# A change to a kernel

A Trainium2 kernel in raw Bass. Each change is traced through the code before it is run; then its result is given, and at the end why.

## The inputs

From the reference program:

~~~python
kernel_name = 'mk_seq_preln_d2_jaxref_r4_b30a8e'
~~~

The reference program's inputs, by name, type and shape:

~~~text
L0_attn_X: float32 [8, 512, 256]
L0_attn_W_Q: float32 [256, 256]
L0_attn_W_K: float32 [256, 256]
L0_attn_W_V: float32 [256, 256]
L0_ffn_Wr: float32 [8, 256]
L0_ffn_br: float32 [8]
L0_ffn_W1: float32 [8, 1024, 256]
L0_ffn_b1: float32 [8, 1024]
L0_ffn_W2: float32 [8, 256, 1024]
L0_ffn_b2: float32 [8, 256]
L1_attn_Wqkv: float32 [768, 256]
L1_attn_Wo: float32 [256, 256]
L1_ffn_wqkv: float32 [2, 256, 1536]
L1_ffn_q_scale: float32 [2, 64]
L1_ffn_k_scale: float32 [2, 64]
L1_ffn_wo: float32 [2, 512, 256]
L1_ffn_ln_g: float32 [2, 256]
L1_ffn_ln_b: float32 [2, 256]
L1_ffn_w1: float32 [2, 256, 1364]
L1_ffn_b1: float32 [2, 1364]
L1_ffn_w2: float32 [2, 682, 256]
L1_ffn_b2: float32 [2, 256]
~~~

## The kernel

This version passes the check below. Parts that the changes do not touch are left out, as marked.

~~~python
from contextlib import ExitStack
import numpy as np
import concourse.bass as bass
from concourse import mybir
F32 = mybir.dt.float32
F32R = mybir.dt.float32r
BF16 = mybir.dt.bfloat16
I32 = mybir.dt.int32
U32 = mybir.dt.uint32
ALU = mybir.AluOpType
ACT = mybir.ActivationFunctionType
AX = mybir.AxisListType.X
P = 128
B, L, D = 8, 512, 256
NT = L // P
DC = D // P
NS = 2
# ... lines 18 to 27 left out
class Chain:
    def __init__(self, eng, sem):
        self.eng, self.sem, self.n = eng, sem, 0
    def mark(self, ins):
        self.n += 1
        ins.then_inc(self.sem, 1)
        return self.n
    def step(self, ins):
        self.eng.wait_ge(self.sem, self.mark(ins))
    def wait(self, n):
        self.eng.wait_ge(self.sem, n)
def tile_stats(dve, chain, parts, stats, t):
    for i, src in enumerate(parts(t)):
        last = chain.mark(dve.bn_stats(stats[:, t, 6 * i:6 * i + 6], src))
# ... lines 42 to 44 left out
        last = tile_stats(dve, chain, parts, stats, t)
# ... lines 46 to 48 left out
        last = chain.mark(dve.bn_aggr(mv[:, t, :], stats[:, t, 0:6 * n]))
# ... lines 50 to 54 left out
        for src, dst in zip(parts(t), out(t)):
            yield dve.tensor_scalar(dst, src, mv[:, t, 0:1], rstd[:, t:t + 1], ALU.subtract, ALU.mult)
def phase_attn0(nc, g):
    with ExitStack() as ctx:
        def sb(name, shape, dt=F32):
            return ctx.enter_context(nc.sbuf_tensor(f"a_{name}", shape, dt))
# ... lines 61 to 63 left out
        def sem(name):
            sems.append(ctx.enter_context(nc.semaphore(f"a_{name}", num=LOOP_SEMS + len(sems))))
            return sems[-1]
        def sem2(name):
            return [sem(f"{name}{s}") for s in range(NS)]
# ... lines 69 to 81 left out
        probs = stream("probs", [P, L])
        probsT = stream("probsT", [P, NT, P])
# ... lines 84 to 86 left out
        bank = [[ctx.enter_context(nc.psum_tensor(f"bank{s}{i}", [P, L], F32)) for i in range(4)]
                for s in range(NS)]
        consts_in = g.once("consts_in")
        x_moved = [g.once(f"x_moved{s}") for s in range(NS)]
        x_in = sem2("x_in")
        dve_chain, var_ready, rstd_ready = sem("dve_chain"), sem2("var_ready"), sem2("rstd_ready")
        xn_ready, xnT_psum, xnT_ready = sem2("xn_ready"), sem2("xnT_psum"), sem2("xnT_ready")
        qk_psum, qk_mults, qk_ready = sem2("qk_psum"), sem2("qk_mults"), sem2("qk_ready")
        v_psum, v_ready = sem2("v_psum"), sem2("v_ready")
        scores_ready, nmax_ready, probs_ready = sem2("scores_ready"), sem2("nmax_ready"), sem2("probs_ready")
        probsT_psum, probsT_ready = sem2("probsT_psum"), sem2("probsT_ready")
        o_psum, x1_ready = sem2("o_psum"), sem2("x1_ready")
        logits_psum, logits_read, kept = sem2("logits_psum"), sem2("logits_read"), sem2("kept")
# ... lines 100 to 104 left out
        with nc.Block() as block:
# ... lines 106 to 112 left out
            def _(act):
                for dst, src in CONSTS:
                    act.dma_start(dst[:], src).then_inc(consts_in, 16)
# ... lines 116 to 120 left out
        with nc.Fori(0, PAIRS) as pair:
            with nc.Block() as block:
# ... lines 123 to 138 left out
                def _(dve):
# ... lines 140 to 159 left out
                    def decayed(s, qt):
# ... lines 161 to 163 left out
                        dve.tensor_tensor(probsT[s][:].rearrange("p a b -> p (a b)"), bank[s][2][:],
# ... lines 165 to 217 left out
                def _(act):
                    def xnT_out(s, k):
                        for c in range(DC):
                            act.wait_ge(xnT_psum[s], 2 * k + c + 1)
                            act.activation(xnT[s][:, c, :], bank[s][c][:], ACT.Copy).then_inc(xnT_ready[s], 1)
                    for s in range(NS):
                        xnT_out(s, 0)
                    for s in range(NS):
                        for h in range(2):
                            act.wait_ge(v_psum[s], h + 1)
                            act.activation(v[s][:, 2 * h:2 * h + 2, :].rearrange("p a b -> p (a b)"), bank[s][h][:], ACT.Copy)\
                               .then_inc(v_ready[s], 1)
                    for qt in range(NT):
                        for s in range(NS):
# ... lines 232 to 234 left out
                            act.activation(probs[s][:], bank[s][qt % 2][:], ACT.Exp, bias=nmax[s][:, qt:qt + 1],
# ... lines 236 to 239 left out
                def _(pe):
                    def transposes(s, k):
                        for c in range(DC):
                            for t in range(NT):
                                if c == 0:
                                    pe.wait_ge(xn_ready[s], k * NT + t + 1)
                                last = pe.transpose(bank[s][c][:, t * P:(t + 1) * P], xn[s][:, t, c * P:(c + 1) * P], g.ident[:])
# ... lines 247 to 274 left out
                    def flip(s, qt):
                        pe.wait_ge(probs_ready[s], qt + 1)
                        if qt:
                            pe.wait_ge(probsT_ready[s], qt)
                        for kt in range(NT):
                            last = pe.transpose(bank[s][2][:, (NT - 1 - kt) * P:(NT - kt) * P],
                                                probs[s][:, kt * P:(kt + 1) * P], g.ident[:])
                        last.then_inc(probsT_psum[s], 1)
                    def output(s, qt):
# ... lines 284 to 286 left out
                        for kt in range(NT):
                            last = pe.matmul(bank[s][3][:, 0:D], probsT[s][:, NT - 1 - kt, :], v[s][:, kt, :],
# ... lines 289 to 297 left out
                    for qt in range(NT + 1):
                        for s in range(NS):
                            if qt < NT:
                                scores(s, qt)
                            if qt:
                                flip(s, qt - 1)
# ... lines 304 to 321 left out
class Shared:
    def __init__(self, nc, ctx):
        self.nc, self.ctx = nc, ctx
# ... lines 325 to 333 left out
    def once(self, name):
        return self.ctx.enter_context(self.nc.semaphore(name))
    def keep(self, name, shape, dt=F32):
        return self.ctx.enter_context(self.nc.sbuf_tensor(name, shape, dt))
# ... lines 338 to 340 left out
def phase_route(nc, g):
    TE = TILES * EXPERTS
    with ExitStack() as ctx:
        def sb(name, shape, dt=F32):
            return ctx.enter_context(nc.sbuf_tensor(f"m_{name}", shape, dt))
# ... lines 346 to 355 left out
        rank_psum = ctx.enter_context(nc.psum_tensor("rank_psum", [P, TE], F32))
        total_psum = ctx.enter_context(nc.psum_tensor("total_psum", [P, TE], F32))
# ... lines 358 to 422 left out
def phase_experts(nc, g):
    with ExitStack() as ctx:
        def sb(name, shape, dt=F32):
            return ctx.enter_context(nc.sbuf_tensor(f"m_{name}", shape, dt))
        sems = []
        def sem(name):
            sems.append(ctx.enter_context(nc.semaphore(f"m_{name}", num=LOOP_SEMS + len(sems))))
            return sems[-1]
# ... lines 431 to 444 left out
        xT_bank = [ctx.enter_context(nc.psum_tensor(f"xT_bank{i}", [P, 512], F32)) for i in range(2)]
        h_bank = [ctx.enter_context(nc.psum_tensor(f"h_bank{i}", [P, 4, P], F32)) for i in range(4)]
        y_bank = [ctx.enter_context(nc.psum_tensor(f"y_bank{i}", [P, 512], F32)) for i in range(2)]
        x_in = [sem(f"xs_in{i}") for i in range(XB)]
        xT_psum, xT_ready, w1_staged, w2_staged = sem("xT_psum"), sem("xT_ready"), sem("w1_staged"), sem("w2_staged")
        h_psum, h_done, y_psum, y_ready = sem("h_psum"), sem("h_done"), sem("y_psum"), sem("y_ready")
        h_split, h_ready, w2_split = sem("h_split"), sem("h_ready"), sem("w2_split")
        w2_rest = sem("w2_rest")
        y_out = [sem(f"y_out{i}") for i in range(2)]
        sem_range = range(sems[0].num, sems[-1].num + 1)
        N = PER_LOOP
        with nc.Fori(0, SLOT_LOOPS) as loop:
            with nc.Block() as block:
# ... lines 458 to 476 left out
                def _(dve):
# ... lines 478 to 490 left out
                    def rest_w2(j):
                        dve.wait_ge(w2_split, j + 1)
                        low_w2(dve, j, owner[j % 3], slice(FC // 2, FC)).then_inc(w2_rest, 1)
                    def low_units(j):
                        for h in range(2):
                            f = slice(4 * h, 4 * h + 4)
# ... lines 497 to 523 left out
                def _(pool):
                    for j in range(N):
                        e = pool.value_load(g.owner[0:1, bass.ds(loop * N + j, 1)], min_val=0, max_val=EXPERTS - 1)
                        pool.wait_ge(w2_split, j + 1)
                        low_w2(pool, j, e, slice(0, FC // 2)).then_inc(w2_staged, 1)
                @block.scalar
                def _(act):
                    def xT_out(j):
# ... lines 532 to 534 left out
                        act.activation(xsT[:, j % 2].rearrange("p c n -> p (c n)"), xT_bank[j % 2][:, 0:DC * P], ACT.Copy)\
                           .then_inc(xT_ready, 1)
                    def split(j):
                        if j:
                            act.wait_ge(y_psum, j)
                        for h in range(2):
                            f = slice(4 * h, 4 * h + 4)
                            act.wait_ge(h_done, 2 * j + h + 1)
                            act.activation(h_high[:, f, :], hT[:, j % 2, f, :], ACT.Copy).then_inc(h_split, 1)
# ... lines 544 to 560 left out
                def _(pe):
                    def flip(j):
                        pe.wait_ge(x_in[j % XB], 16 * (j // XB + 1))
                        if j >= 2:
                            pe.wait_ge(xT_ready, j - 1)
                        for c in range(DC):
                            last = pe.transpose(xT_bank[j % 2][:, c * P:(c + 1) * P], xs[:, j % XB, c * P:(c + 1) * P], g.ident[:])
                        last.then_inc(xT_psum, 1)
# ... lines 569 to 591 left out
                    flip(0)
                    for j in range(N + 1):
                        if j + 1 < N:
                            flip(j + 1)
# ... lines 596 to 604 left out
def phase_attn1(nc, g):
    with ExitStack() as ctx:
        def sb(name, shape, dt=F32):
            return ctx.enter_context(nc.sbuf_tensor(f"c_{name}", shape, dt))
# ... lines 609 to 611 left out
        def sem(name):
            sems.append(ctx.enter_context(nc.semaphore(f"c_{name}", num=LOOP_SEMS + len(sems))))
            return sems[-1]
        def sem2(name):
            return [sem(f"{name}{s}") for s in range(NS)]
        QK = 2 * D
        KEYS = NT * (NT + 1) // 2 * P
# ... lines 619 to 624 left out
        probsT = stream("cprobsT", [P, 2, 2, KEYS])
        early = [a[:].rearrange("p c i k -> p (c i k)") for a in probsT]
# ... lines 627 to 634 left out
        CHUNKS = H1 // 2
# ... lines 636 to 643 left out
        bank = [[ctx.enter_context(nc.psum_tensor(f"cbank{s}{i}", [P, L], F32)) for i in range(4)]
# ... lines 645 to 651 left out
        x_in, row_copied = sem2("cx_in"), sem2("row_copied")
        x2_ready, dve_chain, var_ready, rstd_ready = sem2("x2_ready"), sem("c_chain"), sem2("cvar"), sem2("crstd")
        xn_ready, xnT_psum, xnT_ready = sem2("cxn_ready"), sem2("cxnT_psum"), sem2("cxnT_ready")
        qk_psum, v_psum, v_ready = sem2("cqk_psum"), sem2("cv_psum"), sem2("cv_ready")
        turned, rotated, high_ready = sem2("turned"), sem2("rotated"), sem2("high_ready")
        q_split, k_split = sem2("q_split"), sem2("k_split")
        qkT_psum, qkT_ready = sem2("qkT_psum"), sem2("qkT_ready")
        scores_ready, nmax_ready, probs_ready = sem2("cscores"), sem2("cnmax_r"), sem2("cprobs_r")
        nmax_high, nmax_split, nmaxT_psum, nmaxT_ready = sem("nmax_high"), sem("nmax_split"), sem("nmaxT_psum"), sem("nmaxT_ready")
        nmax_rows = [sem2(f"nmax_rows{i}") for i in range(2)]
        turned_scores, banned_out, pv_done, o_ready = sem2("turned_scores"), sem2("banned_out"), sem("pv_done"), sem("o_ready")
        oT_psum, oT_ready, raw_ready, raw_psum = sem2("oT_psum"), sem2("oT_ready"), sem("raw_ready"), sem("raw_psum")
        wo_psum, x3_ready = sem2("wo_psum"), sem2("x3_ready")
# ... lines 665 to 671 left out
        units = [(c, qt, i, n) for c in range(CHUNKS) for qt, i, n in ((3, 0, 1), (3, 1, 1), (2, 0, 1), (2, 1, 1), (1, 0, 2), (0, 0, 2))]
        pieces = [(c, i, kts) for c in range(CHUNKS) for kts in ((0,), (1,), (3, 2)) for i in range(2)]
        UNITS = len(units)
        assert UNITS == len(pieces) == CHUNKS * PER_CHUNK
# ... lines 676 to 678 left out
        for u in range(UNITS + MAX_LAG):
            if u < UNITS:
# ... lines 681 to 691 left out
        with nc.Block() as block:
# ... lines 693 to 718 left out
            def _(dve):
                dve.tensor_copy(identr[:], g.ident[:]).then_inc(c_set, 1)
# ... lines 721 to 732 left out
        with nc.Fori(0, PAIRS) as pair:
            with nc.Block() as block:
# ... lines 735 to 755 left out
                def _(pool):
# ... lines 757 to 761 left out
                    def low_q(s, t):
                        pool.wait_ge(high_ready[s], 2 * t + 1)
                        src, high = cosed[s][:, 0:D].rearrange("p (h d) -> p h d", d=DH1), qhl[s][:, :, 0, :]
                        pool.tensor_tensor(qhl[s][:, :, 1, :], src, high.bitcast(F32), ALU.subtract).then_inc(q_split[s], 1)
# ... lines 766 to 778 left out
                    def split_maxima(c):
# ... lines 780 to 783 left out
                        src = nmax[:, c % 2].rearrange("p t s i -> p t (s i)")
                        high, low = (nmax_hl[:, c % 2, :, a:2 * NS * 2:2] for a in range(2))
                        pool.tensor_copy(high, src).then_inc(nmax_high, 1)
                        pool.wait_ge(nmax_high, c + 1)
                        pool.tensor_tensor(low, src, high.bitcast(F32), ALU.subtract).then_inc(nmax_split, 1)
                    def ban_keys(s, c, part):
                        pool.wait_ge(probs_ready[s], PER_CHUNK * c + 2 * (part + 1))
                        for kt in ((0,), (1,), (2, 3))[part]:
                            diagonal = probsT[s][:, c % 2, :, key_start[kt]:key_start[kt] + P]
                            pool.affine_select(diagonal, diagonal, [[0, 2], [1, P]], ALU.is_ge, 0.0, base=0, channel_multiplier=-1)\
                                .then_inc(banned_out[s], 1)
                    for u in range(UNITS + SCORE_LAG + 1):
# ... lines 796 to 799 left out
                        if j >= 1 and j % 2 and j < UNITS:
# ... lines 801 to 805 left out
                def _(dve):
# ... lines 807 to 814 left out
                    def turn(s, t):
# ... lines 816 to 823 left out
                        src, out = heads(bank[s][0][:]), heads(sined[s][:])
                        dve.tensor_tensor(heads(cosed[s][:]), src, rope[:, t, :, 0, :].unsqueeze(2).to_broadcast([P, 2, H1, DH1]),
                                          ALU.mult).then_inc(turned[s], 1)
                        for a in range(2):
                            dve.tensor_tensor(out[:, :, :, a::2], src[:, :, :, 1 - a::2],
                                              rope[:, t, :, 1, a::2].unsqueeze(2).to_broadcast([P, 2, H1, DH1 // 2]),
                                              ALU.mult).then_inc(turned[s], 1)
                    def parts(s, t):
# ... lines 832 to 838 left out
                        for dst, src in hi:
                            dve.tensor_copy(dst, src.unsqueeze(2).to_broadcast(twice)).then_inc(high_ready[s], 1)
                        dve.wait_ge(high_ready[s], 2 * (t + 1))
                        dve.tensor_tensor(khl[s][:, :, 3, :], k, khl[s][:, :, 0, :].bitcast(F32), ALU.subtract).then_inc(k_split[s], 1)
                    def row_max(s, u):
                        c, qt, i, n = units[u]
# ... lines 845 to 869 left out
                    for u in range(UNITS):
# ... lines 871 to 898 left out
                def _(act):
                    for s in range(NS):
                        for c in range(DC):
                            act.wait_ge(xnT_psum[s], c + 1)
                            act.activation(xnT[s][:, c, :], bank[s][c][:], ACT.Copy).then_inc(xnT_ready[s], 1)
                    def qkT_out(s, t, i):
                        act.wait_ge(qkT_psum[s], 4 * t + i + 1)
                        dst = (qT, kT)[i // 2][s]
                        act.activation(dst[:, 4 * (i % 2):4 * (i % 2) + 4, t * P:(t + 1) * P],
                                       bank[s][2 + i % 2][:].rearrange("p (a b) -> p a b", b=P), ACT.Copy).then_inc(qkT_ready[s], 1)
                    for i in range(len(turns) + LAG):
# ... lines 910 to 912 left out
                        if i < len(turns):
                            s, t = turns[i]
                            act.wait_ge(v_psum[s], t + 1)
                            act.activation(v[s][:, t, :, 0:DH1], bank[s][1][:, 0:D].rearrange("p (h d) -> p h d", d=DH1), ACT.Copy)\
                               .then_inc(v_ready[s], 1)
                    def maxima_out(c):
# ... lines 919 to 922 left out
                        act.activation(nmaxT[:, c % 2, :], score_place("maxima", c)[0:32, :].bitcast(F32R), ACT.Copy).then_inc(nmaxT_ready, 1)
                    def exps(s, j):
                        c, i, kts = pieces[j]
                        act.wait_ge(turned_scores[s], j + 1)
                        if j % PER_CHUNK == 0 and c >= 2:
                            act.wait_ge(pv_done, 3 * (c - 1))
                        k0, w = key_start[min(kts)], sum((NT - kt) * P for kt in kts)
                        act.activation(probsT[s][:, c % 2, i, k0:k0 + w], turned_place(j, s)[:, 0:w], ACT.Exp).then_inc(probs_ready[s], 1)
                    def raw_out(c):
                        act.wait_ge(pv_done, 3 * (c + 1))
                        act.activation(raw[:, c, :], sum_bank[:], ACT.Copy).then_inc(raw_ready, 1)
                    for u in range(UNITS + SCORE_LAG + 3):
                        if (u - MAX_LAG) % PER_CHUNK == PER_CHUNK - 1 and PER_CHUNK <= u - MAX_LAG + 1 <= UNITS:
# ... lines 936 to 939 left out
                        for s in range(NS):
                            if 0 <= j < UNITS:
                                exps(s, j)
                    for s in range(NS):
                        for c in range(DC):
                            act.wait_ge(oT_psum[s], c + 1)
                            act.activation(oT[s][:, c, :], bank[s][2 + c][:], ACT.Copy).then_inc(oT_ready[s], 1)
                @block.tensor
                def _(pe):
                    def transposes(s):
                        for c in range(DC):
                            for t in range(NT):
                                if c == 0:
                                    pe.wait_ge(xn_ready[s], t + 1)
                                last = pe.transpose(bank[s][c][:, t * P:(t + 1) * P], xn[s][:, t, c * P:(c + 1) * P], g.ident[:])
# ... lines 955 to 969 left out
                    def flip_qk(s, t, which):
                        pe.wait_ge((q_split, k_split)[which][s], t + 1)
                        for i in (2 * which, 2 * which + 1):
                            if 4 * t + i >= 2:
                                pe.wait_ge(qkT_ready[s], 4 * t + i - 1)
                            out = bank[s][2 + i % 2]
                            for a in range(4):
                                p = 4 * (i % 2) + a
                                src = (qhl, khl)[i // 2][s][:, 2 * p:2 * p + 2].rearrange("p h a d -> p (h a d)")
                                last = pe.transpose(out[:, a * P:(a + 1) * P].bitcast(F32R), src, identr[:])
# ... lines 980 to 988 left out
                    def scores(u):
                        c, qt, i0, n = units[u]
                        for s in range(NS):
                            if u == 0:
                                pe.wait_ge(qkT_ready[s], 4 * NT)
# ... lines 994 to 996 left out
                        for i in range(n):
                            for s in range(NS):
                                h = head(s, c, i0 + i)
                                r, p = slice(64 * (h % 2), 64 * (h % 2) + 64), h // 2
                                pe.matmul(score_place("scores", u, s)[:, i * 2 * P:i * 2 * P + wide], qT[s][r, p, qt * P:(qt + 1) * P],
                                          kT[s][r, p, 0:wide], start=True, stop=False)
                            for half in range(2):
                                for s in range(NS):
                                    h = head(s, c, i0 + i)
                                    r = slice(64 * (h % 2), 64 * (h % 2) + 64)
                                    at = i * 2 * P + qt * P
                                    last = pe.matmul(score_place("scores", u, s)[:, at:at + P], g.mask[r, 3 * half, :], g.mask[r, 3 * half + 2, :],
# ... lines 1009 to 1017 left out
                    def scores_turned(j):
# ... lines 1019 to 1025 left out
                        for kt in kts:
                            q0 = min(kt, NT - 2)
                            at = 2 * P if kt == NT - 1 else 0
                            for s in range(NS):
                                h = head(s, c, i)
                                r, p = slice(64 * (h % 2), 64 * (h % 2) + 64), h // 2
                                last = pe.matmul(turned_place(j, s)[:, at - (kt - q0) * P:at + (NT - kt) * P], kT[s][r, p, kt * P:(kt + 1) * P],
# ... lines 1033 to 1035 left out
                    def output(c, part):
# ... lines 1037 to 1040 left out
                        for kt in ((0,), (1,), (2, 3))[part]:
                            for i in range(2):
                                for s in range(NS):
                                    h = head(s, c, i)
                                    r, n = 32 * (2 * i + s), (NT - kt) * P
                                    last = pe.matmul(sum_bank[r:r + 32, kt * P:L], v[s][:, kt, h, :],
                                                     probsT[s][:, c % 2, i, key_start[kt]:key_start[kt] + n],
                                                     start=kt == 0, stop=kt == NT - 1, tile_position=(0, r))
                        last.then_inc(pv_done, 1)
# ... lines 1050 to 1057 left out
                    for u in range(UNITS + SCORE_LAG + 3):
                        if u < UNITS:
                            scores(u)
                        if (u - MAX_LAG) % PER_CHUNK == PER_CHUNK - 1 and PER_CHUNK <= u - MAX_LAG + 1 <= UNITS:
                            flip_maxima((u - MAX_LAG) // PER_CHUNK)
                        j = u - SCORE_LAG
                        if 0 <= j < UNITS:
                            scores_turned(j)
                        for part in range(3):
                            if j >= 3 and (j - 3 - 2 * part) % PER_CHUNK == 0 and 0 <= j - 3 - 2 * part < UNITS:
                                output((j - 3 - 2 * part) // PER_CHUNK, part)
                    pe.wait_ge(raw_ready, CHUNKS)
                    for k in range(2 * NT):
                        if k >= 4:
                            pe.wait_ge(o_ready, k - 3)
                        for i in range(4):
                            last = pe.transpose(end_bank[k % 4][:, i * P:(i + 1) * P], raw[:, 4 * (k % 2) + i, k // 2 * P:(k // 2 + 1) * P], g.ident[:])
                        last.then_inc(raw_psum, 1)
                    for s in range(NS):
                        pe.wait_ge(o_ready, 2 * NT)
                        for c in range(DC):
                            for t in range(NT):
                                last = pe.transpose(bank[s][2 + c][:, t * P:(t + 1) * P], o[:, t, s, 4 * c:4 * c + 4, :].rearrange("p c d -> p (c d)"), g.ident[:])
                            last.then_inc(oT_psum[s], 1)
                        pe.wait_ge(oT_ready[s], DC)
# ... lines 1083 to 1099 left out
H2, DH2 = 8, 64
INNER = H2 * DH2
HP2 = H2 // 2
HID = 682
UC = (HID + P - 1) // P
def phase_layer(nc, g, layer):
    final = layer == 1
    with ExitStack() as ctx:
        def sb(name, shape, dt=F32):
            return ctx.enter_context(nc.sbuf_tensor(f"l{layer}_{name}", shape, dt))
        def stream(name, shape, dt=F32):
            return [sb(f"{name}{s}", shape, dt) for s in range(NS)]
        def paired(name, shape, other, other_shape):
# ... lines 1113 to 1115 left out
            return first, nc.alloc_sbuf_tensor_at(f"l{layer}_{other}", other_shape, F32R, offset=offset)
# ... lines 1117 to 1119 left out
        def sem(name):
            sems.append(ctx.enter_context(nc.semaphore(f"l{layer}_{name}", num=LOOP_SEMS + len(sems))))
            return sems[-1]
        def sem2(name):
            return [sem(f"{name}{s}") for s in range(NS)]
# ... lines 1125 to 1134 left out
        scales = sb("scales", [P, 2, DH2])
        scaled = sb("scaled", [P, NT, 4, DH2])
# ... lines 1137 to 1146 left out
        probsT = [f[:, HP2:UC, :].rearrange("p a (b n) -> p a b n", n=P) for f in flipped]
        kT = stream("kT", [P, HP2, L])
        v = stream("v", [P, NT, INNER])
        gate = [a[:, 0:2, :] for a in v]
        hn = [a[:, 2:NT, :].rearrange("p a (b n) -> p (a b) n", n=D) for a in v]
        probs = stream("probs", [P, 3, 2, 2 * P])
        y = [a[:, 0:2].rearrange("p a b n -> p (a b) n") for a in probs]
        rot = [[work[s][:, 1, :], probs[s][:, 0:2].rearrange("p a b c -> p (a b c)")] for s in range(NS)]
        oT, part = paired_streams("oT", [P, HP2, L], "part", [P, DC, L + 1])
        stats, mv = stream("stats", [P, NT, 12]), stream("mv", [P, NT, 2])
# ... lines 1157 to 1163 stand in the diff
        stored, first_in = [g.once(f"stored{layer}{s}") for s in range(NS)], g.once(f"first_in{layer}")
        y_in, yT_psum, yT_ready, yT_split = sem2("y_in"), sem2("yT_psum"), sem2("yT_ready"), sem2("yT_split")
        affine, hT_high, u_done, u_high = sem2("affine"), sem2("hT_high"), sem2("u_done"), sem2("u_high")
        qkv_psum, squared, v_ready, summed = sem2("qkv_psum"), sem2("squared"), sem2("v_ready"), sem2("summed")
        rooted, inv_ready, turned, added = sem2("rooted"), sem2("inv_ready"), sem2("turned"), sem2("added")
        q_rotated, k_rotated = sem2("q_rotated"), sem2("k_rotated")
# ... lines 1170 to 1176 stand in the diff
        ag_psum, gate_ready, u_ready = sem2("ag_psum"), sem2("gate_ready"), sem2("u_ready")
        w2_psum, y2_ready, x_in, xadded = sem2("w2_psum"), sem2("y2_ready"), sem2("x_in"), sem2("xadded")
        sem_range = range(sems[0].num, sems[-1].num + 1)
        assert len(sem_range) == len(sems)
        units = [[(cp, w, r ^ s) for cp in range(HP2 // 2) for w in range(NT) for r in range(2)] for s in range(NS)]
        turns = [(s, t) for t in range(NT) for s in range(NS)]
        LAG = 3
        LEAD = 3
        chunks = [(0, c) for c in range(LEAD)] + [turn for c in range(UC - LEAD) for turn in ((1, c), (0, c + LEAD))] +\
# ... lines 1186 to 1194 left out
        SPLIT_SRC = [g.w1d[layer].rearrange("(c p) n -> p c n", p=P),
                     g.w2d[layer][0:WHOLE].rearrange("(c p) n -> p c n", p=P), g.w2d[layer][WHOLE:HID]]
        LOADS = [(wqkv_raw[:], g.wqkv[layer].rearrange("(c p) n -> p c n", p=P)), (rope, g.rope2),
                 (scales[:, 0, :], g.qs[layer].partition_broadcast(P)), (scales[:, 1, :], g.ks[layer].partition_broadcast(P))]
        LATE = [(lng[:, 0, :], g.lng[layer]), (lng[:, 1, :], g.lnb[layer]), (b1[:], g.b1l[layer]),
                 (b2[:], g.b2l[layer].partition_broadcast(P)), (wo[:], g.wo[layer].rearrange("(c p) n -> p c n", p=P))]
        LATE_ALL = 16 * (len(halves) + len(LATE))
        with nc.Block() as block:
            @block.sync
            def _(sp):
                for dst, src in LOADS:
                    sp.dma_start(dst, src).then_inc(w_in, 16)
                for s in range(NS):
                    sp.dma_start(came[s][:], g.y_d[layer][s].rearrange("(t p) n -> p t n", p=P)).then_inc(first_in, 16)
                sp.wait_ge(w_set, NS)
                for s in range(NS):
                    sp.dma_start(g.y_d[layer][B + s].rearrange("(p a) n -> p (a n)", p=DH2), kT[s][0:DH2].rearrange("p a b -> p (a b)"))\
                      .then_inc(stored[s], 16)
                for (raw, _, _), src in zip(halves, SPLIT_SRC):
                    sp.dma_start(raw, src).then_inc(late_in, 16)
                for dst, src in LATE:
                    sp.dma_start(dst, src).then_inc(late_in, 16)
# ... lines 1217 to 1220 left out
            def _(dve):
# ... lines 1222 to 1225 left out
                for i in range(2):
                    dve.tensor_tensor(scaled[:, :, 2 * i, :], rope[:, :, 2 * i, :],
                                      scales[:, i, :].unsqueeze(1).to_broadcast([P, NT, DH2]), ALU.mult).then_inc(w_set, 1)
                    for a in range(2):
                        h = DH2 // 2
# ... lines 1231 to 1237 left out
            def _(act):
                act.wait_ge(w_in, 16 * len(LOADS))
                act.activation(wqkv[1][:], wqkv_raw[:], ACT.Copy).then_inc(w_high, 1)
        with nc.Block() as block:
            def heads(a):
                return a.rearrange("p (h d) -> p h d", d=DH2)
            def normalise(eng, s, t, i):
                space = heads(rot[s][t % 2][:, i * INNER:(i + 1) * INNER])
                return eng.tensor_tensor(space, space, inv[s][:, i * H2:(i + 1) * H2].unsqueeze(2).to_broadcast([P, H2, DH2]), ALU.mult)
            @block.sync
            def _(sp):
                for pair in range(PAIRS):
                    for s in range(NS):
                        sp.wait_ge(y1_ready[s], pair * NT + NT)
                        if pair + 1 < PAIRS:
                            sp.dma_start(came[s][:], g.y_d[layer][pair * NS + (NS + s)].rearrange("(t p) n -> p t n", p=P)).then_inc(y_in[s], 16)
# ... lines 1254 to 1257 left out
                    dst = g.out if final else g.y_d[layer + 1]
# ... lines 1259 to 1262 left out
            def _(pool):
                for pair in range(PAIRS):
                    def add(s, t, j):
                        cols = slice(j * INNER, (j + 1) * INNER)
# ... lines 1267 to 1278 left out
                    def scale_probs(s, u):
                        n = (1 + min(units[s][u][1], 1)) * P
                        pool.wait_ge(rinv_ready[s], pair * UNITS + u + 1)
                        for h in range(2):
                            pool.tensor_scalar(probs[s][:, u % 3, h, 0:n], probs[s][:, u % 3, h, 0:n], rinv[s][:, u, h:h + 1], 1.0, ALU.mult, ALU.mult)\
                                .then_inc(normed[s], 1)
# ... lines 1285 to 1293 left out
                    for u in range(UNITS):
# ... lines 1295 to 1312 left out
            def _(dve):
# ... lines 1314 to 1321 left out
                for pair in range(PAIRS):
# ... lines 1323 to 1327 left out
                    def turn(s, t):
# ... lines 1329 to 1334 left out
                        h, rot_t = DH2 // 2, rot[s][t % 2]
                        for i in range(2):
                            src = heads(bank[s][i][:])
                            dst, dst2 = (heads(a[:, i * INNER:(i + 1) * INNER]) for a in (rot_t, rot2[s]))
                            dve.wait_ge(squared[s], pair * (2 * NT) + 2 * t + i + 1)
                            dve.tensor_tensor(dst, src, scaled[:, t, 2 * i:2 * i + 1, :].to_broadcast([P, H2, DH2]), ALU.mult).then_inc(turned[s], 1)
                            for a in range(2):
                                dve.tensor_tensor(dst2[:, :, a * h:(a + 1) * h], src[:, :, (1 - a) * h:(2 - a) * h],
# ... lines 1343 to 1349 left out
                    def row_max(s, u):
                        w = units[s][u][1]
                        dve.wait_ge(scores_ready[s], pair * UNITS + u + 1)
                        S = bank[s][u % 2][:].rearrange("p (h k) -> p h k", h=2)
                        dve.tensor_reduce(nmax[s][:, u, :], S[:, :, 0:(1 + min(w, 1)) * P], AX, ALU.max, negate=True).then_inc(nmax_ready[s], 1)
                    def invert_sums(s, u):
                        dve.wait_ge(probs_ready[s], pair * (2 * UNITS) + 2 * (u + 1))
                        dve.reciprocal(rinv[s][:, u, :], rsum[s][:, u, :]).then_inc(rinv_ready[s], 1)
                    if pair == 0:
                        for s in range(NS):
                            low_parts(s, 0)
                    for i in range(len(turns) + 1):
                        if i < len(turns):
                            turn(*turns[i])
                        if i:
                            s, t = turns[i - 1]
                            invert(s, t)
                            dve.wait_ge(added[s], pair * (2 * NT) + 2 * t + 1)
                            dve.wait_ge(inv_ready[s], pair * NT + t + 1)
# ... lines 1369 to 1381 stand in the diff
                    def parts(s):
                        late = bank[s][2][:].rearrange("p (t n) -> p t n", t=NT)
                        return lambda t: [y[s][:, t, 0:P], late[:, t, :]]
                    def measure(s):
                        dve.wait_ge(y1_ready[s], pair * NT + NT)
                        dve.wait_ge(shifted[s], pair + 1)
                        row_stats(dve, chain, var_ready[s], parts(s), stats[s], mv[s], ve[s])
                    def norm(s):
                        for ins in normalised_rows(dve, rstd_ready[s], pair + 1, parts(s), mv[s], rstd[s],
                                                   lambda t: [hn[s][:, t, 0:P], hn[s][:, t, P:D]]):
# ... lines 1392 to 1442 left out
            def _(act):
                def rows_out(s, pair):
                    for c in range(DC):
                        act.wait_ge(yT_psum[s], pair * DC + c + 1)
                        act.activation(yT[s][:, c, c:L + c], bank[s][2 + c][:, 0:L], ACT.Copy).then_inc(yT_ready[s], 1)
                for pair in range(PAIRS):
# ... lines 1449 to 1451 left out
                    def qT_out(s, t):
                        act.wait_ge(qkT_psum[s], pair * (2 * NT) + 2 * t + 1)
                        act.activation(qT[s][:, :, t * P:(t + 1) * P], bank[s][3][:].rearrange("p (a b) -> p a b", b=P), ACT.Copy)\
                           .then_inc(qkT_ready[s], 1)
                    def kT_out(s, t):
                        act.wait_ge(qkT_psum[s], pair * (2 * NT) + 2 * t + 2)
                        src = bank[s][kT_bank(t)][:].rearrange("p (a b) -> p a b", b=P)
                        act.activation(kT[s][:, :, t * P:(t + 1) * P], src, ACT.Copy).then_inc(qkT_ready[s], 1)
# ... lines 1460 to 1467 left out
                    for i in range(len(turns) + LAG):
# ... lines 1469 to 1479 left out
                            square_root(*turns[i - 1])
                        if before:
                            kT_out(*before)
                        if now:
                            s, t = now
                            act.wait_ge(qkv_psum[s], pair * (3 * NT) + 3 * (t + 1))
                            act.activation(v[s][:, t, :], bank[s][2][:], ACT.Copy).then_inc(v_ready[s], 1)
                    def exps(s, u):
                        w = units[s][u][1]
# ... lines 1489 to 1507 stand in the diff
                        act.activation(oT[s][:, 2 * cp:2 * cp + 2, w * P:(w + 1) * P], bank[s][3][:, 0:2 * P].rearrange("p (a b) -> p a b", b=P),
                                       ACT.Copy).then_inc(oT_ready[s], 1)
                    for u in range(UNITS + 3):
                        for s in range(NS):
# ... lines 1512 to 1518 stand in the diff
                    def high_rows(s):
                        for c in range(DC):
                            act.wait_ge(affine[s], pair * DC + c + 1)
                            act.activation(part[s][:, c, 1:L + 1], hT[s][:, c, 1:L + 1], ACT.Copy).then_inc(hT_high[s], 1)
                    def high(s, c):
                        r = rows(c)
                        act.wait_ge(u_done[s], pair * UC + c + 1)
                        act.activation(u_high_part[s][0:r, c, :], uT[s][0:r, c, :], ACT.Copy).then_inc(u_high[s], 1)
                    act.wait_ge(late_in, LATE_ALL)
# ... lines 1528 to 1545 left out
            def _(pe):
                def flip_rows(s, pair):
                    if pair:
                        pe.wait_ge(y_in[s], pair * 16)
                    for c in range(DC):
                        for t in range(NT):
                            last = pe.transpose(bank[s][2 + c][:, t * P:(t + 1) * P], came[s][:, t, c * P:(c + 1) * P], g.ident[:])
                        last.then_inc(yT_psum[s], 1)
                for pair in range(PAIRS):
# ... lines 1555 to 1574 left out
                    def flip_qk(s, t, i):
# ... lines 1576 to 1578 left out
                        elif 2 * t + i >= 1:
                            pe.wait_ge(qkT_ready[s], pair * (2 * NT) + 2 * t + i)
                        for a in range(HP2):
                            last = pe.transpose(bank[s][kT_bank(t) if i else 3][:, a * P:(a + 1) * P], rot[s][t % 2][:, i * INNER + a * P:i * INNER + (a + 1) * P], g.ident[:])
                        last.then_inc(qkT_psum[s], 1)
                    def scores(u, streams=range(NS)):
                        for s in streams:
                            if u == 0:
                                pe.wait_ge(qkT_ready[s], pair * (2 * NT) + 2)
                                pe.wait_ge(turned[s], pair * (6 * NT) + 6 * NT)
                            if u == 2:
                                pe.wait_ge(qkT_ready[s], pair * (2 * NT) + 2 * NT)
                            if u >= 2:
                                pe.wait_ge(probs_ready[s], pair * (2 * UNITS) + 2 * (u - 1))
                        for h in range(2):
                            for s in streams:
                                cp, w, half = units[s][u]
                                k0, n = (w - 1, 2) if w else (0, 1)
                                r, p = slice(DH2 * half, DH2 * (half + 1)), 2 * cp + h
                                pe.matmul(bank[s][u % 2][:, 2 * P * h:2 * P * h + n * P], qT[s][r, p, w * P:(w + 1) * P],
                                          kT[s][r, p, k0 * P:(k0 + n) * P], start=True, stop=False)
                            for part in range(2):
                                for s in streams:
                                    cp, w, half = units[s][u]
                                    n = 2 if w else 1
                                    r = slice(DH2 * half, DH2 * (half + 1))
                                    last = pe.matmul(bank[s][u % 2][:, 2 * P * h:2 * P * h + n * P], g.mask[r, 3 * part, :],
                                                     g.mask[r, 3 * part + 3 - n:3 * part + 3, :].rearrange("p a b -> p (a b)"),
# ... lines 1607 to 1623 stand in the diff
                            if u and u % 2 == 0:
                                pe.wait_ge(oT_ready[s], pair * (UNITS // 2) + u // 2)
                        cp, w, _ = units[0][u]
                        k0, n = (w - 1, 2) if w else (0, 1)
                        for h in range(2):
                            for k in range(n):
                                for s in range(NS):
                                    half = units[s][u][2]
                                    head = (2 * (2 * cp + h) + half) * DH2
                                    last = pe.matmul(bank[s][3][DH2 * half:DH2 * (half + 1), h * P:(h + 1) * P], v[s][:, k0 + k, head:head + DH2],
                                                     probsT[s][:, u % 2, 2 * h + k, :], start=k == 0, stop=k == n - 1, tile_position=(0, DH2 * half))
                                    if h == 1 and k == n - 1:
                                        last.then_inc(pv_done[s], 1)
# ... lines 1637 to 1647 left out
                            for u in range(2):
                                scores(u, [i - (len(turns) + LAG - NS)])
                        for j in range(3):
                            if i < len(turns):
                                project(*turns[i], j)
                            if i >= LAG and j < 2:
                                flip_qk(*turns[i - LAG], j)
                    for u in range(UNITS + 3):
                        if 2 <= u < UNITS:
# ... lines 1657 to 1665 stand in the diff
                        if t >= 2:
                            pe.wait_ge(y1_ready[s], pair * NT + t - 1)
                        for c in range(HP2):
                            last = pe.matmul(bank[s][t % 2][:, 0:D], oT[s][:, c, t * P:(t + 1) * P], wo[:, c, :], start=c == 0, stop=c == HP2 - 1)
                        last.then_inc(wo_psum[s], 1)
                    def shift(s):
                        pe.wait_ge(y1_ready[s], pair * NT + NT)
                        late = bank[s][2][:].rearrange("p (t n) -> p t n", t=NT)
                        pe.matmul(late, g.shift[:, 0, :], y[s][:, :, P:D], start=True, stop=False)
                        pe.matmul(late[:, 1:NT, :], g.shift[:, 1, :], y[s][:, 0:NT - 1, P:D], start=False, stop=True).then_inc(shifted[s], 1)
                    def flip_hn(s):
                        for c in range(DC):
                            for t in range(NT):
                                pe.wait_ge(hn_ready[s], pair * (2 * NT) + 2 * (t + 1))
                                last = pe.transpose(bank[s][c][:, t * P:(t + 1) * P], hn[s][:, t, c * P:(c + 1) * P], g.ident[:])
# ... lines 1681 to 1715 left out
def shape_tables():
# ... lines 1717 to 1726 left out
    t["ident"] = np.eye(P, dtype=f)
# ... lines 1728 to 1762 left out
def build(nc, g):
    with g.ctx:
        g.ident, g.shift = g.keep("ident", [P, P]), g.keep("shift", [P, 2, P])
# ... lines 1766 to 1774 left out
        with nc.sbuf_tensor("mask_f32", [P, 6, P], F32) as mask_f32, nc.Block() as block:
            @block.sync
            def _(sp):
                for dst, src in [(g.ident, g.ident_d), (g.shift, g.shift_d), (mask_f32, g.mask_d)]:
                    sp.dma_start(dst[:], src).then_inc(tables_in, 16)
# ... lines 1780 to 1784 left out
        with ExitStack() as experts:
            def sb(name, shape, dt=F32):
                return experts.enter_context(nc.sbuf_tensor(name, shape, dt))
# ... lines 1788 to 1791 left out
            with nc.sbuf_tensor("zrow", [P, ZEROED * D], F32) as zrow:
# ... lines 1793 to 1798 left out
        for layer in range(2):
            phase_layer(nc, g, layer)
def kernel(**inputs):
# ... lines 1802 to 1810 left out
    laid_out = {
# ... lines 1812 to 1822 left out
        "ident_d": tables["ident"], "shift_d": tables["shift"], "mask_d": tables["mask"],
# ... lines 1824 to 1837 left out
~~~

## The check

Each version is built for the chip and then run in the instruction-level simulator with its race detector on. The run must end, and the outputs must be finite and agree with the reference within bounds. A version can fail by a data race, a semaphore race, a deadlock, NaN or inf, wrong values, a read of memory that it has not written, or a refusal by the build. The simulator fills memory that was never written with NaN and refuses most reads of bytes that still belong to an earlier tile.

## Change 1, to the kernel above

~~~diff
--- before.py
+++ after.py
@@ -1157,7 +1157,8 @@
         ve, rstd = stream("ve", [P, NT]), stream("rstd", [P, NT])
         UNITS = HP2 * NT
         nmax, rsum, rinv = stream("nmax", [P, UNITS, 2]), stream("rsum", [P, UNITS, 2]), stream("rinv", [P, UNITS, 2])
-        bank = [[ctx.enter_context(nc.psum_tensor(f"l{layer}_bank{s}{i}", [P, L], F32)) for i in range(4)]
+        turned_banks = ctx.enter_context(nc.psum_tensor(f"l{layer}_turned", [P, NS, L], F32))
+        bank = [[turned_banks[:, s, :] if i == 2 else ctx.enter_context(nc.psum_tensor(f"l{layer}_bank{s}{i}", [P, L], F32)) for i in range(4)]
                 for s in range(NS)]
         w_in, w_set, w_high = g.once(f"w_in{layer}"), g.once(f"w_set{layer}"), g.once(f"w_high{layer}")
         late_in, late_high, late_split = (g.once(f"{n}{layer}") for n in ("late_in", "late_high", "late_split"))
@@ -1170,7 +1171,7 @@
         qkT_psum, qkT_ready = sem2("qkT_psum"), sem2("qkT_ready")
         scores_ready, nmax_ready, probs_ready, normed = sem2("scores"), sem2("nmax_r"), sem2("probs_r"), sem2("normed")
         rinv_ready = sem2("rinv_ready")
-        pT_psum, pT_ready, pv_done, oT_ready = sem2("pT_psum"), sem2("pT_ready"), sem2("pv_done"), sem2("oT_ready")
+        pT_psum, pT_ready, pv_done, oT_ready = sem("pT_psum"), sem2("pT_ready"), sem2("pv_done"), sem2("oT_ready")
         wo_psum, y1_ready, shifted = sem2("wo_psum"), sem2("y1_ready"), sem2("shifted")
         chain_sem, var_ready, rstd_ready, hn_ready = sem("chain"), sem2("var"), sem2("rstd_r"), sem2("hn_ready")
         biased, hT_psum, hT_ready = sem2("biased"), sem2("hT_psum"), sem2("hT_ready")
@@ -1369,13 +1370,22 @@
                             normalise(dve, s, t, 0).then_inc(q_rotated[s], 1)
                         if i < len(turns):
                             norms(*turns[i])
-                    for u in range(UNITS + 1):
-                        for s in range(NS):
-                            if u:
+                    def pT_out(s, u):
+                        dve.wait_ge(pT_psum, pair * UNITS + u + 1)
+                        if u >= 2:
+                            dve.wait_ge(pv_done[s], pair * UNITS + u - 1)
+                        blocks = slice(0, 4) if units[s][u][1] else slice(0, 4, 2)
+                        src = turned_banks[:].rearrange("p a (s b q) -> p s b a q", s=NS, q=DH2)[:, s, blocks]
+                        dve.tensor_copy(probsT[s][:, u % 2, blocks, :].rearrange("p b (a q) -> p b a q", a=2), src).then_inc(pT_ready[s], 1)
+                    for u in range(UNITS + 2):
+                        for s in range(NS):
+                            if 0 < u <= UNITS:
                                 invert_sums(s, u - 1)
                         for s in range(NS):
                             if u < UNITS:
                                 row_max(s, u)
+                        if u >= 2:
+                            pT_out(1, u - 2)
                     def residual(s, t):
                         dve.wait_ge(wo_psum[s], pair * NT + t + 1)
                         dve.tensor_tensor(y[s][:, t, :], bank[s][t % 2][:, 0:D], came[s][:, t, :], ALU.add).then_inc(y1_ready[s], 1)
@@ -1489,19 +1499,17 @@
                         n = (1 + min(w, 1)) * P
                         act.wait_ge(nmax_ready[s], pair * UNITS + u + 1)
                         if u >= 3:
-                            act.wait_ge(pT_psum[s], pair * UNITS + u - 2)
+                            act.wait_ge(pT_psum, pair * UNITS + u - 2)
                         for h in range(2):
                             act.activation(probs[s][:, u % 3, h, 0:n], bank[s][u % 2][:, 2 * P * h:2 * P * h + n], ACT.Exp,
                                            bias=nmax[s][:, u, h:h + 1], accum_out=rsum[s][:, u, h:h + 1]).then_inc(probs_ready[s], 1)
                     def pT_out(s, u):
-                        act.wait_ge(pT_psum[s], pair * UNITS + u + 1)
+                        act.wait_ge(pT_psum, pair * UNITS + u + 1)
                         if u >= 2:
                             act.wait_ge(pv_done[s], pair * UNITS + u - 1)
-                        if units[s][u][1]:
-                            act.activation(probsT[s][:, u % 2].rearrange("p a b -> p (a b)"), bank[s][2][:], ACT.Copy).then_inc(pT_ready[s], 1)
-                        else:
-                            act.activation(probsT[s][:, u % 2, 0:4:2, :], bank[s][2][:].rearrange("p (a b) -> p a b", b=P)[:, 0:4:2, :], ACT.Copy)\
-                               .then_inc(pT_ready[s], 1)
+                        blocks = slice(0, 4) if units[s][u][1] else slice(0, 4, 2)
+                        src = turned_banks[:].rearrange("p a (s b q) -> p s b a q", s=NS, q=DH2)[:, s, blocks]
+                        act.activation(probsT[s][:, u % 2, blocks, :].rearrange("p b (a q) -> p b a q", a=2), src, ACT.Copy).then_inc(pT_ready[s], 1)
                     def oT_out(s, i):
                         cp, w = i // NT, i % NT
                         act.wait_ge(pv_done[s], pair * UNITS + 2 * (i + 1))
@@ -1512,7 +1520,7 @@
                             if u < UNITS:
                                 exps(s, u)
                         for s in range(NS):
-                            if 2 <= u < UNITS + 2:
+                            if s == 0 and 2 <= u < UNITS + 2:
                                 pT_out(s, u - 2)
                             if u >= 3 and u % 2 == 0:
                                 oT_out(s, (u - 3) // 2)
@@ -1607,17 +1615,21 @@
                                                      start=False, stop=part == 1)
                                     if h == 1 and part == 1:
                                         last.then_inc(scores_ready[s], 1)
-                    def flip(s, u):
-                        w = units[s][u][1]
-                        if u == 0:
-                            pe.wait_ge(qkT_ready[s], pair * (2 * NT) + 2 * NT)
-                        pe.wait_ge(normed[s], pair * (2 * UNITS) + 2 * (u + 1))
-                        if u:
-                            pe.wait_ge(pT_ready[s], pair * UNITS + u)
-                        for h in range(2):
-                            for k in range(1 + min(w, 1)):
-                                last = pe.transpose(bank[s][2][:, (2 * h + k) * P:(2 * h + k + 1) * P], probs[s][:, u % 3, h, k * P:(k + 1) * P], g.ident[:])
-                        last.then_inc(pT_psum[s], 1)
+                    def flip(u):
+                        for s in range(NS):
+                            if u == 0:
+                                pe.wait_ge(qkT_ready[s], pair * (2 * NT) + 2 * NT)
+                            pe.wait_ge(normed[s], pair * (2 * UNITS) + 2 * (u + 1))
+                            if u:
+                                pe.wait_ge(pT_ready[s], pair * UNITS + u)
+                        for s in range(NS):
+                            for h in range(2):
+                                for k in range(1 + min(units[s][u][1], 1)):
+                                    at = (4 * s + 2 * h + k) * DH2
+                                    for a in range(2):
+                                        r = slice(DH2 * a, DH2 * (a + 1))
+                                        last = pe.transpose(turned_banks[:, a, at:at + DH2], probs[s][r, u % 3, h, k * P:(k + 1) * P], g.ident[r, r])
+                        last.then_inc(pT_psum, 1)
                     def output(u):
                         for s in range(NS):
                             pe.wait_ge(pT_ready[s], pair * UNITS + u + 1)
@@ -1657,9 +1669,8 @@
                             scores(u)
                         if u >= 3:
                             output(u - 3)
-                        for s in range(NS):
-                            if 2 <= u < UNITS + 2:
-                                flip(s, u - 2)
+                        if 2 <= u < UNITS + 2:
+                            flip(u - 2)
                     def attended(s, t):
                         if t == 0:
                             pe.wait_ge(oT_ready[s], pair * (UNITS // 2) + UNITS // 2)
~~~

### Trace

1. The hunks, in order.
- Hunk 1: new PSUM tensor `turned_banks` [P, NS, L] fp32; `bank[s][2]` becomes `turned_banks[:, s, :]`.
- Hunk 2: `pT_psum` goes from one semaphore per stream to a single one.
- Hunk 3: VectorE gains `pT_out`, called as `pT_out(1, u - 2)`; its loop runs to `UNITS + 2`. It reads `turned_banks`, writes `probsT[1]`, increments `pT_ready[1]`.
- Hunk 4: ScalarE `exps` and `pT_out` wait on the single `pT_psum`; `pT_out` reads a strided view of `turned_banks`.
- Hunk 5: ScalarE calls `pT_out` for `s == 0` only.
- Hunk 6: `flip(u)` handles both streams, with 64-row transposes into `turned_banks[:, a, at:at + DH2]`, one increment of `pT_psum`.
- Hunk 7: the PE loop calls `flip(u - 2)` once per trip.

2. Space and shape. `turned_banks` holds 2 × 512 × 4 B = 4096 B per partition, two banks, call them T0 = `[:, 0, :]` and T1 = `[:, 1, :]`. With six other banks the total is 8, as before. `bank[s][2]` is still a full [P, 512] bank per stream for its other users.

3. Constants. `UNITS = HP2 * NT` = 16; `units[s]` has 2 × 4 × 2 = 16 entries, which agrees. `w` is the same for both streams at a given u; only `r ^ s` differs. u = 0, 1, 8, 9 have w = 0.

4. Layout written by `flip`. `at = (4 * s + 2 * h + k) * DH2`: stream 0 gives columns 0, 64, 128, 192; stream 1 gives 256, 320, 384, 448, ending at 512. The input `probs[s][r, u % 3, h, k * P:(k + 1) * P]` is [64, 128], the output is [128, 64], and `g.ident[r, r]` is [64, 64] on the same partitions as the input. Queries 0..63 (a = 0) land in T0, queries 64..127 (a = 1) in T1. Row tile 0 writes only T0 and row tile 64 only T1, so the two row tiles never share a bank. Each bank now holds both streams, over all 128 partitions.

5. Layout read. `rearrange("p a (s b q) -> p s b a q", s=NS, q=DH2)` gives b = 512 / (2 × 64) = 4, column = 256 s + 64 b + q, which equals `at` for b = 2h + k. The destination `"p b (a q) -> p b a q"` puts query 64 a + q in block b. For w = 0, k = 0 only, so blocks 0 and 2 are written and `slice(0, 4, 2)` reads blocks 0 and 2. The values match the old layout, and no column is read that this flip did not write. Both operands have three free dims; PSUM is a legal source for ScalarE and VectorE.

6. Counts of `pT_psum`. One increment per `flip`, 16 per pair. `pT_out(s, u)` waits for `pair * 16 + u + 1`: 1 at u = 0, 9 at u = 8, 16 at u = 15, each met by `flip(u)`. `exps(s, u)` waits for `u - 2`, that is `flip(u - 3)`, the last reader of slot `u % 3` of `probs`. The increment sits on the last transpose; the Trainium skill, "TensorE: Matmul & The Clock Gate", states that matmuls finish in program order even across tiles, so that one increment covers all of them.

7. Does the next flip overwrite unread columns? `flip(u)` waits `pT_ready[s] >= pair * UNITS + u` for both s before the first transpose. `pT_ready[0]` is now raised only by ScalarE and `pT_ready[1]` only by VectorE, 16 each per pair (VectorE trips u = 2..17 give units 0..15). Both reads of unit u − 1 have finished when `flip(u)` begins. `probsT[s][:, u % 2]` is guarded on both engines by `pv_done[s] >= u - 1`, that is `output(u - 2)`. This closes.

8. Is there a cycle? VectorE trip u: `invert_sums(u - 1)`, `row_max(u)`, `pT_out(1, u - 2)`. PE trip u: `scores(u)`, `output(u - 3)`, `flip(u - 2)`.
- Trip 2: `flip(0)` needs `normed` 2, from `invert_sums(0)` in VectorE trip 1. `pT_out(1, 0)` then proceeds.
- Trip 3: `scores(3)` needs `probs_ready` 4, from `exps(1)`. `output(0)` needs `pT_ready[1]` 1, from VectorE trip 2, whose `row_max(2)` needs only `scores(2)`. `flip(1)` needs `invert_sums(1)`, also trip 2.
- Trip 9: `pT_out(1, 7)` needs `flip(7)` (PE trip 9) and `pv_done` 6 (`output(5)`, PE trip 8); neither depends on VectorE trip 10.
- Trip 17: `pT_out(1, 15)` needs `flip(15)`; `output(15)` follows in PE trip 18.
The call of `scale_probs` on GpSimd stands in lines 1295 to 1312, which are left out. Among the printed waits every one points backwards, so no hang appears.

9. Do the two readers meet in a bank? ScalarE, in its trip 2, runs `act.wait_ge(pT_psum, pair * UNITS + u + 1)` with value 1, then reads T0[:, 0:64], T0[:, 128:192], T1[:, 0:64], T1[:, 128:192]. VectorE, in its trip 2, runs `dve.wait_ge(pT_psum, pair * UNITS + u + 1)` with the same value 1, then reads T0[:, 256:320], T0[:, 384:448] and the same columns of T1. Both cover partitions 0..127, so all four quadrants of both banks.
Waits before the ScalarE copy: `nmax_ready` for `exps(s, 2)`, raised by `row_max(s, 2)`, which precedes the VectorE copy in its queue and so says nothing of its end. Waits before the VectorE copy: `probs_ready` for `exps(s, 1)` and `scores_ready`, both earlier than the ScalarE copy. Neither engine waits on the other's `pT_ready`; only PE does. The same holds at u = 8 (both released at 9) and u = 15 (both at 16), where w > 0 at u = 15 makes each read 256 columns per bank.
The Trainium skill, "PSUM — Partial Sum Buffer", states that a ScalarE read and a VectorE read of one bank and quadrant collide even at disjoint columns, and that PSUM has to be guarded by bank and quadrant rather than by address. The two copies are released by one increment and nothing orders them: a PSUM bank conflict, sixteen times per pair, in both layers. Before the change each bank had one reader, ScalarE, at this point.

10. Entry into the loop. `flip(0)` now writes T0 and T1 together, the old `bank[0][2]` and `bank[1][2]`. It waits `qkT_ready[s] >= 8` for both streams first, and `normed[s]`, which follows `exps(s, 0)`, itself behind the ScalarE copies of `bank[s][2]` into `v[s]` on a FIFO queue. Earlier readers are done.

11. Exit. `shift(s)` writes all of `bank[s][2]` after `y1_ready[s]`; on PE it follows `output(15)`, which waited `pT_ready[s] >= 16` for both s. Both copies of unit 15 have ended, so the later users of T0 and T1 are ordered.

12. Neighbours and removed waits. The VectorE copy sits between `row_max` and the next `invert_sums`, which share no operand with it. The three waits of the old `flip(s, u)` all survive in `flip(u)`. Stream 1's `pT_out` waits moved to VectorE unchanged. `oT_out(1, ...)` keeps its own `pv_done` wait, and the earlier bytes under `probsT[1]` are behind the same `pT_psum` wait as before.

13. Weighing. Shapes, indices, counts and the wait graph hold, so neither wrong values from layout nor a hang follows from the printed lines. The 64-row transposes meet the tile-position rule and keep row tiles in separate banks, so a build refusal is possible only through builder behaviour not printed. The fault that stands is step 9: ScalarE's `pT_out(0, 0)` and VectorE's `pT_out(1, 0)` read the same two banks with no ordering between them, first at `pT_psum` = 1 in pair 0 of layer 0. The lack of ordering holds on every schedule. The remaining doubt is whether the detector counts two reads at disjoint columns, which the Trainium skill does not say. The forecast is a failure by PSUM bank conflict.

Verdict before the run: it fails with a data race (chance of passing: 30 in 100).

### Result

The version failed with a data race.

~~~text
PsumBankConflict: PSUM bank conflict (core 0): Activation READ(l0_turned) and the earlier DVE READ(l0_turned) both use PSUM bank 0, partitions 0-31, and nothing orders them: the earlier instruction is DVE instruction #1730 and engine Activation is only synchronized with DVE instructions through #1729.
Prior Instruction I-6575 : DVE TensorCopy wait:S[l0_pT_psum]>=1 out=[dt.float32@l0_flipped1_set+2048:[[3072, 128], [256, 2], [1, 128]]] in=[dt.float32@l0_turned_set+256:[[1024, 128], [128, 2], [512, 2], [1, 64]]]  update:S[l0_pT_ready1]++1
Current Instruction I-8477 : ACT Activation wait:S[l0_pT_psum]>=1 out=[dt.float32@l0_flipped0_set+2048:[[3072, 128], [256, 2], [1, 128]]] in=[dt.float32@l0_turned_set:[[1024, 128], [128, 2], [512, 2], [1, 64]], 0, 1, 0] func=ActivationFunctionType.Copy  update:S[l0_pT_ready0]++1
~~~

## Trying a fix

Step 9 found this fault. The message's Activation and DVE reads are `pT_out(0, 0)` and `pT_out(1, 0)`, both released at `l0_pT_psum` >= 1; DVE instruction #1730 is the unordered VectorE copy. VectorE must await `pT_ready[0]`, since only `s == 1` runs there.

~~~diff
--- before.py
+++ after.py
@@ -1373,4 +1373,5 @@
                     def pT_out(s, u):
                         dve.wait_ge(pT_psum, pair * UNITS + u + 1)
+                        dve.wait_ge(pT_ready[0], pair * UNITS + u + 1)
                         if u >= 2:
                             dve.wait_ge(pv_done[s], pair * UNITS + u - 1)
~~~

VectorE now starts after ScalarE's copy of unit u; `flip(u + 1)` waits for both copies, so the next ScalarE read follows VectorE's. No cycle appears: before its copy ScalarE needs only `row_max(s, u + 2)`, earlier in VectorE's queue, and older PE work. The next increment of `pT_ready[0]` follows the new wait through that flip. A second fault in left-out lines or in the 64-row transposes remains possible, but looks less likely than a pass. Chance of passing: 85 in 100.

The patched version passed the check.

The run confirms that `pT_ready[0]` orders the two copies; the patched version was not run on a chip. It cures the fault: both copies stay on their engines, but those of one unit no longer overlap. "VectorE must await `pT_ready[0]`" is too strong: a ScalarE wait for `pT_ready[1]` is another place. The argument that no cycle appears rests in part on left-out lines: the PE work includes `flip(u)`, which waits for `normed`, raised by GpSimd's `scale_probs`, whose call is not printed.

## Why change 1 failed

The deciding rule comes from the Trainium skill, "PSUM — Partial Sum Buffer": two engines must not access one bank and quadrant at once, reads at disjoint columns included. In the original kernel each stream's transposes had their own bank and ScalarE alone copied them out, so no second engine read either bank at this point.

A chip would be harmed (not run): by that page, colliding readers raise `PSUM_COLLISION` and mostly get wrong data whenever the two copies overlap.

The trace in hindsight. Step 9 decided it, and its columns 0:64, 128:192 and 256:320, 384:448 match the printed patterns. The message settles the doubt of step 13: the detector counts two reads at disjoint columns. The failing run also shows that the build accepts the 64-row transposes, which the patched version keeps. Step 8 rested on the left-out call of `scale_probs` and said so; the last sentence of step 12, on earlier bytes under `probsT[1]`, rested on the left-out allocation of `flipped`.

To carry over. When two of TensorE, ScalarE and VectorE access PSUM, list the banks and quadrants that each access touches. If accesses of two engines share a bank and quadrant and no wait orders them, disjoint columns do not protect them, even when both are reads.
